# A change to a kernel

A Trainium2 kernel in Tile. Each change is traced through the code before it is run; then its result is given, and at the end why.

## The inputs

From the reference program:

~~~python
kernel_name = 'mk_gnn_ffn_d1_gnn_r16_c94e8f'
~~~

The reference program's inputs, by name, type and shape:

~~~text
x: float32 [3125, 768]
src: int32 [50000]
dst: int32 [50000]
L0_gnn_W1: float32 [768, 768]
L0_gnn_a_src1: float32 [8, 96]
L0_gnn_a_dst1: float32 [8, 96]
L0_gnn_b1: float32 [768]
L0_gnn_W2: float32 [768, 768]
L0_gnn_a_src2: float32 [1, 768]
L0_gnn_a_dst2: float32 [1, 768]
L0_gnn_b2: float32 [768]
L0_ffn_router_w: float32 [8, 768]
L0_ffn_probe_w: float32 [24, 768]
L0_ffn_router_emb: float32 [8, 24]
L0_ffn_fatigue: float32 [8]
L0_ffn_energy: float32 [8]
L0_ffn_w_fast1: float32 [8, 768, 192]
L0_ffn_w_slow1: float32 [8, 768, 192]
L0_ffn_h_fast1: float32 [8, 768, 192]
L0_ffn_m_gate1: float32 [8]
L0_ffn_b1: float32 [8, 192]
L0_ffn_w_fast2: float32 [8, 192, 768]
L0_ffn_w_slow2: float32 [8, 192, 768]
L0_ffn_h_fast2: float32 [8, 192, 768]
L0_ffn_m_gate2: float32 [8]
L0_ffn_b2: float32 [8, 768]
~~~

## The kernel

This version passes the check below. Parts that the changes do not touch are left out, as marked.

~~~python
import math
from contextlib import ExitStack
import numpy as np
import concourse.bass as bass
import concourse.tile as tile
from concourse import mybir
F32 = mybir.dt.float32
F16 = mybir.dt.float16
I32 = mybir.dt.int32
I16 = mybir.dt.int16
AF = mybir.ActivationFunctionType
OP = mybir.AluOpType
AX = mybir.AxisListType
PSUM = bass.MemoryType.PSUM
DRAM = bass.MemoryType.DRAM
N = 3125
C = 768
E = 50000
NT = 25
NP = NT * 128
OFF = 28
EC = 391
GT = 8
NG = 49
NTL = NG * GT
WIN = 64
YW = WIN + 8 * (GT - 1)
H1 = 8
HS = 97 * H1
RW1 = 16 + 2 * HS
RW2 = 16 + 2 * C
# ... lines 32 to 37 stand in the diff
RR = 41
def window(g):
    d = 3 + 46 * math.sqrt((g + 0.5) / NG * (1 - (g + 0.5) / NG))
    lo = max(0, OFF - 2 * math.ceil(d / 2))
    return lo, min(WIN, OFF + 2 * math.ceil((d + 8) / 2))
def constants():
    p = np.arange(128)
    c16 = np.zeros((128, 448 + MT), np.float16)
    c16[:, :128] = np.eye(128)
    c16[:, 128:192] = np.arange(64)
# ... lines 48 to 54 stand in the diff
    c32[:, 137] = p >= OFF
    c32[:, 138] = p < N + OFF - 128 * (NT - 1)
# ... lines 57 to 69 stand in the diff
    nc = tc.nc
    V, A, T, G, SY = nc.vector, nc.scalar, nc.tensor, nc.gpsimd, nc.sync
    es = ExitStack()
    with es:
        per = es.enter_context(tc.tile_pool(name="per", bufs=1))
        dram = es.enter_context(tc.tile_pool(name="dram", bufs=1, space=DRAM))
        pstack = es.enter_context(ExitStack())
        gnn = pstack.enter_context(tc.tile_pool(name="gnn", bufs=1, side="right"))
        qstack = pstack.enter_context(ExitStack())
        g1 = qstack.enter_context(tc.tile_pool(name="g1", bufs=1, side="right"))
        def dtile(name, shape, dt):
            if name in a:
                return a[name]
            return dram.tile(shape, dt, name=name)
# ... lines 84 to 90 stand in the diff
        iota128 = c16[:, 320:448]
        iota56h = c16[:, 448:]
        idf = c32[:, 0:128]
        iota8 = c32[:, 128:136]
        rev128 = c32[:, 136:137]
        vfirst = c32[:, 137:138]
# ... lines 97 to 103 stand in the diff
        def flag(kind=0):
            nflag[kind] += 1
            return flg[:, kind, nflag[kind] - 1:nflag[kind]]
        idx = gnn.tile([128, NTL], I32)
        drel = gnn.tile([128, NTL], F16)
        alall = g1.tile([128, NT, 16], F32)
        almh = g1.tile([128, NT + 1, 2, 16], F16)
        shift = g1.tile([128, 8, 2, 128], F16)
# ... lines 112 to 120 stand in the diff
        rf = per.tile([128, 6, RR], F32)
        lnb = gnn.tile([128, 2], F32)
        def rsqrt_steps(out, var, t, scale, eps=1e-5):
            w = out.shape[1]
            v, y, u = t[:, 0, :w], t[:, 1, :w], t[:, 2, :w]
            V.tensor_scalar(v, var, eps, None, op0=OP.add)
            yield
            V.tensor_scalar(u.bitcast(I32), v.bitcast(I32), 1, None, op0=OP.logical_shift_right)
            yield
            V.tensor_scalar(y.bitcast(I32), u.bitcast(I32), -1.0, float(0x5f3759df), op0=OP.mult, op1=OP.add)
            yield
            for r in range(3):
                V.scalar_tensor_tensor(u, y, -0.5, y, op0=OP.mult, op1=OP.mult)
                yield
                V.tensor_tensor(u, u, v, op=OP.mult)
                yield
                V.scalar_tensor_tensor(y, u, 1.5, y, op0=OP.add, op1=OP.mult)
                yield
            V.tensor_scalar(out, y, scale, None, op0=OP.mult)
            yield
        def rsqrt(*args):
            for _ in rsqrt_steps(*args):
                pass
        steps = []
        def tick(n=1):
            while steps and n > 0:
                try:
                    next(steps[0])
                    n -= 1
                except StopIteration:
                    steps.pop(0)
        def colmax(pool, pp, out, inp, w):
            ps = pp.tile([16, 128], F32, name="misc")
            T.transpose(ps[:w], inp, idf)
# ... lines 155 to 235 left out
        with ExitStack() as p1:
            one = p1.enter_context(tc.tile_pool(name="p1c", bufs=1))
            sb = p1.enter_context(tc.tile_pool(name="p1", bufs=2))
            pp = p1.enter_context(tc.tile_pool(name="p1p", bufs=1, space=PSUM))
# ... lines 240 to 245 left out
            mv = one.tile([128, NT, 2], F32)
            rs = one.tile([128, NT], F32)
            nm = one.tile([128, NT], F32)
            tn = one.tile([128, 3, 5], F32)
            def stats(i):
                st = sb.tile([128, 2, 6], F32, name="st")
# ... lines 252 to 254 left out
            def scale(i0, i1):
                yield from rsqrt_steps(rs[:, i0:i1], mv[:, i0:i1, 1], tn, 16.0)
                V.scalar_tensor_tensor(nm[:, i0:i1], mv[:, i0:i1, 0], -1.0, rs[:, i0:i1], op0=OP.mult, op1=OP.mult)
# ... lines 258 to 261 left out
                XN[i] = sb.tile([128, C], F32, name="xn")
# ... lines 263 to 266 left out
                XL[i] = sb.tile([128, C], F16, name="xl")
                (V if i < 2 else G).tensor_tensor(XL[i], XN[i], XH[i], op=OP.subtract)
            def transp(i):
                XT[i] = sb.tile([128, 2, 6, 128], F16, name="xT", bufs=4)
                for hl, s in ((0, XH.pop(i)), (1, XL.pop(i))):
                    pt = pp.tile([128, 6, 128], F16, name=f"pt{hl}")
# ... lines 273 to 277 left out
            def stage(src, eng=SY):
                w = sb.tile([128, C], F32, name="w1r", bufs=6)
                eng.dma_start(w[0:src.shape[0]], src)
                return w
# ... lines 282 to 293 left out
            def mm(i):
                PH[i] = ph = pp.tile([128, 1024], F32, name="ph", bufs=2)
                cols = ((0, 512), (512, C + 16 if i >= VL else C))
                for k in range(6):
                    xh, xl = XT[i][:, 0, k, :], XT[i][:, 1, k, :]
# ... lines 299 to 302 left out
            def mm_v():
                PH["v"] = pv = pp.tile([128, VL, 16], F32, name="misc")
                for i in range(VL):
                    for k in range(6):
                        xh, xl = XT[i][:, 0, k, :], XT[i][:, 1, k, :]
# ... lines 308 to 320 left out
            def prep_vf(k):
                w = w1r[k].rearrange("p (h c) -> p h c", h=H1)
                for j in range(2):
                    for h in range(H1):
                        vj = sb.tile([128, 96], F32, name="vj", bufs=4)
                        V.scalar_tensor_tensor(vj, w[:, h], 1.0, av[:, j, 96 * h:96 * h + 96], op0=OP.mult, op1=OP.mult,
                                               accum_out=vf[:, k, j, h:h + 1])
# ... lines 328 to 343 left out
            def prep_w2(k):
# ... lines 345 to 347 left out
                if k > 0:
# ... lines 349 to 352 left out
                    for j in range(2):
                        tm = sb.tile([128, C], F32, name="tm", bufs=1)
                        V.scalar_tensor_tensor(tm, w, 1.0, a2[:, j], op0=OP.mult, op1=OP.mult,
                                               accum_out=v2f[:, k, j:j + 1])
# ... lines 357 to 366 left out
            MW = {}
            S0 = [one.tile([128, 2, C], F32, name=f"s0{j}") for j in range(2)]
            def moe1(e, s):
# ... lines 370 to 374 left out
                r = MW["a", e]
                if s == 1:
                    G.dma_start(r[0], a["h_fast1"][e].rearrange("(k p) c -> p k c", p=128), accum_op=OP.add)
                if s == 2:
                    V.scalar_tensor_tensor(r[0], r[1], mgb[:, 0, e:e + 1], r[0], op0=OP.mult, op1=OP.add)
                    o = MW["ao"] = sb.tile([128, 6, 2, 192], F16, name="o1", bufs=1)
                    A.activation(o[:, :, 0], r[0], AF.Copy, scale=256.0)
                if s == 3:
                    o = MW["ao"]
                    V.scalar_tensor_tensor(o[:, :, 1], r[0], 256.0, o[:, :, 0], op0=OP.mult, op1=OP.subtract,
                                           accum_out=flag())
                if s == 4:
                    SY.dma_start(w1d[e][:, 0:W1W - 192], MW["ao"].rearrange("p k l c -> p (k l c)"))
            def moe2(e, s):
                if s == 0:
                    r = MW["b", e] = [S0[e % 2], sb.tile([128, 2, C], F32, name="s1")]
# ... lines 391 to 394 left out
                r = MW["b", e]
                if s == 1:
                    G.dma_start(r[0][0:96], a["h_fast2"][e].rearrange("(k p) c -> p k c", p=96), accum_op=OP.add)
                if s == 2:
                    V.scalar_tensor_tensor(r[0][0:96], r[1][0:96], mgb[0:96, 1, e:e + 1], r[0][0:96], op0=OP.mult,
                                           op1=OP.add)
                    o = MW["bo"] = sb.tile([97, 2, 2, C], F16, name="o2", bufs=1)
                    A.activation(o[:, :, 0], r[0][0:97], AF.Copy, scale=256.0)
                if s == 3:
                    o = MW["bo"]
# ... lines 405 to 411 stand in the diff
            def moe_bias(q, s):
                if s == 0:
                    for r in (0, 32):
                        SY.dma_start(bt[r:r + 1], a["fb1"][2 * q:2 * q + 2].rearrange("(o e) c -> o e c", o=1))
                else:
                    A.activation(bh, bt, AF.Copy, scale=256.0)
                    V.tensor_copy(br[0:1], bh[0:1])
                    V.scalar_tensor_tensor(br[32:33], bt[32:33], 256.0, bh[32:33], op0=OP.mult, op1=OP.subtract)
                    V.tensor_reduce(flag()[32:33], br[32:33], op=OP.add, axis=AX.XY)
                    SY.dma_start(w1d[2 * q:2 * q + 2].rearrange("e p c -> p e c")[:, :, W1W - 192:], br)
# ... lines 422 to 425 left out
            def router_w(s):
                if s == 0:
                    rw = RWP["w"] = sb.tile([128, C], F32, name="w1r", bufs=6)
                    pw = RWP["p"] = sb.tile([128, C], F32, name="w1r", bufs=6)
                    G.memset(rw[32:64], 2.0 ** -8)
# ... lines 431 to 434 left out
                else:
                    steps.append(router_steps())
            def router_steps():
# ... lines 438 to 442 left out
                V.tensor_reduce(n2[:, 0:1], q, op=OP.add, axis=AX.X)
# ... lines 444 to 453 left out
                pe_jobs.append(lambda: router_pe(0, q))
            def router_pe(s, q):
                rw, pw = RWP["w"], RWP["p"][0:24]
                ps = pp.tile([128, 512], F32, name="misc")
                pv = ps[:, 0:384].rearrange("p (k c) -> p k c", k=6)
                c0 = 384 * (s - 1)
                if s == 0:
                    T.transpose(ps[0:24, 0:8], q, idf[0:8, 0:8])
                elif s < 3:
                    T.matmul(ps[0:8, 0:384], RWP["et"], pw[:, c0:c0 + 384], start=True, stop=True)
                else:
                    for k in range(6):
                        T.transpose(pv[:, k, 0:RR], rw[0:RR, 128 * k:128 * k + 128], idf[0:RR, 0:RR])
                def after():
                    if s == 0:
                        RWP["et"] = one.tile([24, 8], F32, name="et")
                        V.tensor_copy(RWP["et"], ps[0:24, 0:8])
                    elif s < 3:
                        V.tensor_copy(rw[32:40, c0:c0 + 384], ps[0:8, 0:384])
                    else:
                        V.tensor_copy(rf, pv[:, :, 0:RR])
                        A.activation(rwh[:, :, 0], rf, AF.Copy, scale=256.0)
                        V.scalar_tensor_tensor(rwh[:, :, 1], rf, 256.0, rwh[:, :, 0], op0=OP.mult, op1=OP.subtract,
                                               accum_out=flag())
                    if s < 3:
                        pe_jobs.append(lambda: router_pe(s + 1, q))
# ... lines 480 to 497 stand in the diff
            def at(i, f, *args):
                jobs.setdefault(i, []).append((f, args))
            for e in range(8):
                i0 = 1 + 5 * e // 2
                for s in (4, 3, 2, 1, 0):
                    d = s + (s > 1)
                    at(i0 + d, moe1, e, s)
                    at(i0 + d + 1, moe2, e, s)
# ... lines 506 to 514 left out
            at(3, lambda: [SY.dma_start(a2[:, j], bc(a[n], C)) for j, n in enumerate(("a_src2", "a_dst2"))])
            at(2, edges, 0)
            at(6, edges, 1)
            with tc.manual_schedule():
                load_x(0)
                SY.dma_start(c16, a["c16"])
                V.memset(lnb, 0.0)
                A.activation(lnb, lnb, AF.Exp)
                w1r = [stage(a["W1"][128 * k:128 * k + 128, :], A) for k in range(6)]
                load_x(1)
                for j, nm_ in enumerate(("a_src1", "a_dst1")):
# ... lines 526 to 528 left out
                SY.dma_start(c32, a["c32"])
# ... lines 530 to 573 left out
                for i in range(NT + 3):
# ... lines 575 to 617 left out
                    for f, args in sorted(jobs.get(i, []), key=lambda x: -x[1][-1] if x[1] else 0):
# ... lines 619 to 622 left out
                V.tensor_reduce(mx[:, 0:8], alall[:, :, 0:8].rearrange("p i h -> p h i"), op=OP.max, axis=AX.X)
                V.tensor_reduce(mx[:, 8:16], alall[:, :, 0:8].rearrange("p i h -> p h i"), op=OP.min, axis=AX.X)
# ... lines 625 to 629 left out
                V.tensor_scalar(sp, sp, 64.0 * 11.0, None, op0=OP.is_gt)
                V.tensor_reduce(flag(1), sp, op=OP.add, axis=AX.X)
                alm = one.tile([128, NT, 16], F32)
                V.tensor_copy(alm[:, :, 0:8], alall[:, :, 8:16])
                V.tensor_tensor(alm[:, :, 8:16], alall[:, :, 8:16], M1[:, None, 0:8].to_broadcast([128, NT, 8]), op=OP.add)
                V.scalar_tensor_tensor(alm[:, :, 8:16], alm[:, :, 8:16], 0.2, alm[:, :, 8:16], op0=OP.mult, op1=OP.max)
                A.activation(almh[:, 0:NT, 0], alm, AF.Copy)
                V.scalar_tensor_tensor(almh[:, 0:NT, 1], alm, 1.0, almh[:, 0:NT, 0], op0=OP.mult, op1=OP.subtract,
                                       accum_out=flag())
# ... lines 639 to 642 left out
        if upto == 1:
            return
        gstack = es.enter_context(ExitStack())
        gp = gstack.enter_context(tc.tile_pool(name="gp", bufs=1))
        mid = gstack.enter_context(tc.tile_pool(name="mid", bufs=1))
        big = gp.tile([128, 8 * (W1W + W2W)], F16, name="big")
        GB = []
        for j in range(3):
# ... lines 651 to 657 stand in the diff
        rgt = mid.tile([128, 3, NT], F32)
        rse = mid.tile([128, 8], F32)
        al2 = mid.tile([128, NT, 2], F32)
        done = set()
        lock = [False]
        def tiles(b):
            return min(GT, EC - GT * b)
        def item(f, name, need=None, xt=False):
# ... lines 666 to 669 left out
        def pop(q):
            for j, f in enumerate(q):
                need, name = getattr(f, "need", None), getattr(f, "name", None)
                if getattr(f, "xt", False) and lock[0]:
                    continue
                if need is None or need in done or need[1] < 0:
                    q.pop(j)()
                    done.add(name)
                    return True
            return False
        def front(lp, pp, tab, rw, H, moving, sbufs, share=False):
# ... lines 681 to 683 left out
            def gather(b, t):
                G.indirect_dma_start(out=GB[b % 3][:, t, 0:rw].bitcast(I32), out_offset=None, in_=tab,
                                     in_offset=bass.IndirectOffsetOnAxis(ap=idx[:, GT * b + t:GT * b + t + 1], axis=0))
            def oh(b):
                o = OH[b] = lp.tile([128, GT, 64], F16, name="oh")
                V.tensor_tensor(o, iota64[:, None, :].to_broadcast([128, GT, 64]),
                                drel[:, GT * b:GT * b + GT, None].to_broadcast([128, GT, 64]), op=OP.is_equal)
                MK[b] = lp.tile([128, GT, 64], I16, name="mk", bufs=3)
                A.activation(MK[b], o, AF.Copy, scale=-1.0)
            def tr(b):
                ps = pp.tile([128, 512], F32, name="pt")
                pt = ps.bitcast(F16)[:, 0:512].rearrange("p (j c) -> p j c", j=4)
                if share:
                    EE[b] = ps[:, 256:]
                o = OH.pop(b)
                for j in range(GT // 2):
                    T.transpose(pt[:, j, :], o[:, 2 * j:2 * j + 2, :].rearrange("p t d -> p (t d)"), idh)
                OT[b] = lp.tile([128, GT // 2, 128], F16, name="oT")
                A.activation(OT[b], pt, AF.Copy)
# ... lines 703 to 740 left out
        with ExitStack() as l1:
            lp = l1.enter_context(tc.tile_pool(name="l1", bufs=2))
            one = l1.enter_context(tc.tile_pool(name="l1c", bufs=1))
            pp = l1.enter_context(tc.tile_pool(name="l1p", bufs=1, space=PSUM))
# ... lines 745 to 758 left out
            def alx(m):
                ps = pp.tile([128, 512], F32, name="e")
# ... lines 761 to 792 left out
            def flip(i):
                RP[i] = pp.tile([128, 2, 512], F32, name="R")
                for h in range(H1):
                    T.transpose(RP[i][:, h // 4, 97 * (h % 4):97 * (h % 4) + 97], QY[i][:, h].rearrange("p u c -> p (u c)"),
                                idf[0:97, 0:97])
                QY.pop(i)
            bg = []
            def pair(i):
# ... lines 801 to 817 left out
                def d3(j):
                    V.scalar_tensor_tensor(q.t, q.e, 1.0, A2b[:, j], op0=OP.mult, op1=OP.mult,
                                           accum_out=al2[:, i, j:j + 1])
                def d4():
                    V.scalar_tensor_tensor(tb[:, 16 + C:], q.e, 1.0, tb[:, 16:16 + C], op0=OP.mult, op1=OP.subtract,
                                           accum_out=flag())
# ... lines 824 to 831 left out
            with tc.manual_schedule():
# ... lines 833 to 835 left out
                for it in range(-2, NG + 1):
                    on = lambda d: 0 <= it + d < NG
# ... lines 838 to 885 left out
        def drive(gen, bg):
            def run():
                try:
                    bg[next(gen)].append(run)
                except StopIteration:
                    pass
            return run
        LS = []
        for ph in range(2):
# ... lines 895 to 899 left out
            q.ei = mid.tile([128, m], I32, name=f"ei{ph}")
            LS.append(q)
        def lists(one, bank, ph):
            n, m, L = (PA, NT)[ph], (MA, MT - MA)[ph], LS[ph]
# ... lines 904 to 931 left out
            src, dst = 0, 1
            d = 1
            while d < n + 1:
                V.tensor_copy(tot[:, dst, 0:d], tot[:, src, 0:d])
                V.tensor_tensor(tot[:, dst, d:], tot[:, src, d:], tot[:, src, :n + 1 - d], op=OP.add)
                src, dst = dst, 3 - src - dst if src + dst != 3 else 0
# ... lines 938 to 1033 left out
        with ExitStack() as l2a:
            pp = l2a.enter_context(tc.tile_pool(name="l2q", bufs=1, space=PSUM))
# ... lines 1036 to 1052 left out
            V.scalar_tensor_tensor(ah[:, 0:NT, 1], alm, 1.0, ah[:, 0:NT, 0], op0=OP.mult, op1=OP.subtract,
                                   accum_out=flag())
            ps = pp.tile([128, 8, 128], F32)
# ... lines 1056 to 1064 left out
        with ExitStack() as l2:
# ... lines 1066 to 1080 left out
            pp = l2.enter_context(tc.tile_pool(name="l2p", bufs=1, space=PSUM))
# ... lines 1082 to 1088 left out
            def smm2(b, t):
                c0, c1 = window(b)
                if t == 0:
                    Y[b] = pp.tile([128, 2, 512], F32, name="Y", bufs=2)
                    for j in range(2):
                        T.matmul(Y[b][:, j, 0:(4, 3)[j] * YW], zero, c16[:, 0:(4, 3)[j] * YW], start=True, stop=False,
# ... lines 1095 to 1106 left out
            bg = [[], [], [], [], []]
            LG = 3
            Q = {}
            def pair(i):
                q = Q[i] = K()
                def w2mm(k0):
                    if k0 == 0:
                        q.ps = pp.tile([128, 1024], F32, name="X")
                    for k in range(k0, k0 + 3):
                        for j, (y, l) in enumerate(((YH[i], 0), (YH[i], 1), (YL[i], 0))):
                            for n0, n1 in ((0, 512), (512, C)):
                                T.matmul(q.ps[:, n0:n1], y[:, k, :], w2[:, k, l, n0:n1], start=(k == 0 and j == 0),
                                         stop=(k == 5 and j == 2))
                    if k0 == 0:
                        done.add(("half", i))
                    else:
                        bg[1].insert(0, item(x1, ("x1", i), ("ln", i - LG - 2)))
                def x1():
# ... lines 1125 to 1138 stand in the diff
                    for j in range(g, h):
                        bg[1].append(Q[j].ln)
                        bg[1].append(Q[j].lo)
                def ln():
                    q.n = lp.tile([128, C], F32, name="xn", bufs=1)
                    A.activation(q.n, q.x, AF.Identity, scale=rs2[:, i:i + 1], bias=nm2[:, i:i + 1])
                    q.t = lp.tile([128, 2 * C], F16, name="xr")
                    A.activation(q.t[:, 0:C], q.n, AF.Copy)
                def lo():
                    V.tensor_tensor(q.t[:, C:], q.n, q.t[:, 0:C], op=OP.subtract)
                    SY.dma_start(tab3[128 * i:128 * i + 128, :], q.t.bitcast(I32))
                    q.T = lp.tile([128, 12, 128], F16, name="xT")
                    bg[2].append(item(lambda: tr(0), None, None, True))
                    bg[2].append(item(lambda: tr(6), ("tr", i), None, True))
                q.ln, q.lo = item(ln, ("ln", i), ("tr", i - 3)), item(lo, ("lo", i), ("rtr", i - 2))
                def tr(k0):
                    pt = pp.tile([128, 6, 128], F16, name="xt")
                    for k in range(6):
                        T.transpose(pt[:, k, :], q.t[:, 128 * (k0 + k):128 * (k0 + k) + 128], idh)
                    A.activation(q.T[:, k0:k0 + 6], pt, AF.Copy)
                    if k0:
                        bg[4].append(item(rtr, ("rtr", i), None, True))
                def rtr():
                    r = pp.tile([128, 512], F32, name="xt")
                    for k in range(6):
                        for j, (xl, hl) in enumerate(((0, 0), (0, 1), (6, 0))):
                            T.matmul(r[:, 0:RR], q.T[:, k + xl, :], rwh[:, k, hl], start=(k == 0 and j == 0),
                                     stop=(k == 5 and j == 2))
                    A.activation(rt[:, i], r[:, 0:RR], AF.Copy)
                    if i == PA - 1:
                        bg[3].append(drive(first(), bg))
                bg[0].append(item(lambda: w2mm(0), None, ("x1", i - 1)))
                bg[0].append(item(lambda: w2mm(3), ("w2", i), ("half", i)))
            def epi2(u):
# ... lines 1173 to 1180 left out
                if u < NG:
                    y = Y.pop(u)
                    n = lp.tile([128, 7, 64], F32, name="n")
                    for j, k0, k1 in ((0, 0, 4), (1, 4, 7)):
                        yv = y[:, j, 0:(k1 - k0) * YW].rearrange("p (k c) -> p k c", c=YW)
                        V.tensor_tensor(n[:, k0:k1], yv[:, :, 0:64], cy[:, k0:k1], op=OP.add)
                        A.activation(CY[u % 2][:, k0:k1, 0:YW - 64], yv[:, :, 64:], AF.Copy)
# ... lines 1188 to 1190 left out
                lo, hi = OFF if u == 0 else 0, N + OFF - 64 * NG if u == NG else 64
                V.tensor_scalar(rz[:, 0], n[:, 6], 1e-30, None, op0=OP.max)
                V.tensor_reduce(zm[:, u:u + 1], n[:, 6, lo:hi], op=OP.min, axis=AX.X)
                V.reciprocal(rz[:, 1], rz[:, 0])
                yn = lp.tile([128, 6, 64], F32, name="yn", bufs=1)
                V.tensor_tensor(yn, n[:, 0:6], rz[:, 1, None, :].to_broadcast([128, 6, 64]), op=OP.mult)
                A.activation(YH[i][:, :, s], yn, AF.Copy)
                def low():
                    V.scalar_tensor_tensor(YL[i][:, :, s], yn, 1.0, YH[i][:, :, s], op0=OP.mult, op1=OP.subtract,
                                           accum_out=flag())
                    if par == 0:
                        bg[1].insert(0, lambda: V.tensor_tensor(XB[i], XB[i], b2b, op=OP.add))
                    else:
                        pair(i)
                bg[1].insert(0, low)
            q3 = one.tile([128, NT, 24], F32)
            tn3 = one.tile([128, 3, NT], F32)
            gn = route_const(mid, tn3, q3)
# ... lines 1209 to 1220 stand in the diff
                        f.gather(b, t)
                for it in range(-2, NG + 2):
                    on = lambda d: 0 <= it + d < NG
                    def some(k, n):
                        while n > 0 and pop(bg[k]):
                            n -= 1
                    def part(t0, t1):
                        for t in range(t0, t1):
                            if on(0) and t < tiles(it):
# ... lines 1230 to 1237 stand in the diff
                    tick(1)
                    if 0 <= it - 1 <= NG:
                        epi2(it - 1)
                    tick(1)
                    if on(1):
                        f.wb(it + 1)
                    tick(1)
                    if on(2):
                        f.oh(it + 2)
                    if on(1):
                        f.wc(it + 1)
                    tick(1)
                    if on(1):
                        f.build(it + 1)
                    some(0, 1)
                    if on(2):
                        f.tr(it + 2)
# ... lines 1255 to 1267 left out
                    some(3, 1)
                    if on(2):
                        f.ex(it + 2)
                while any(bg) or steps:
                    tick(3)
                    pop_any = [pop(bg[k]) for k in (0, 0, 1, 2, 1, 2, 1, 4, 3)]
                    assert any(pop_any) or steps
            k = one.tile([128, 1], F32)
# ... lines 1276 to 1282 stand in the diff
            return
        pstack.close()
        with ExitStack() as m:
            one = m.enter_context(tc.tile_pool(name="moc", bufs=1))
            sb = m.enter_context(tc.tile_pool(name="mo", bufs=2))
            pp = m.enter_context(tc.tile_pool(name="mop", bufs=1, space=PSUM))
            on16 = one.tile([128, 128], F16)
# ... lines 1290 to 1389 stand in the diff
        bad = per.tile([128, 1], I32)
        with ExitStack() as m:
            one = m.enter_context(tc.tile_pool(name="fl", bufs=1))
            pp = m.enter_context(tc.tile_pool(name="flp", bufs=1, space=PSUM))
            k = one.tile([128, NFL], F32)
            V.tensor_scalar(k, flg[:, 0], -1e30, None, op0=OP.is_gt)
            V.scalar_tensor_tensor(k, flg[:, 0], 1e30, k, op0=OP.is_lt, op1=OP.mult)
            b2 = one.tile([128, 3], F32)
            V.tensor_reduce(b2[:, 0:1], k, op=OP.add, axis=AX.X)
            V.tensor_scalar(b2[:, 0:1], b2[:, 0:1], float(NFL), None, op0=OP.is_lt)
            V.tensor_reduce(b2[:, 1:2], flg[:, 1], op=OP.max, axis=AX.X)
            V.tensor_scalar(b2[:, 1:2], b2[:, 1:2], 0.5, None, op0=OP.is_gt)
            bh = one.tile([128, 1], F16)
            V.tensor_tensor(bh, b2[:, 0:1], b2[:, 1:2], op=OP.add)
            ps = pp.tile([128, 1], F32)
            T.matmul(ps, ones, bh, start=True, stop=True)
            V.tensor_copy(bad, ps)
        bv = nc.values_load(bad[0:1, 0:1], min_val=0, max_val=256)
        with tc.If(bv > 0):
            slow(tc, a, dram, c16, c32, rf, route, rsqrt)
def slow(tc, a, dram, c16, c32, rf, route, rsqrt):
    nc = tc.nc
    V, A, T, G, SY = nc.vector, nc.scalar, nc.tensor, nc.gpsimd, nc.sync
    iota128 = c16[:, 320:448]
    idf = c32[:, 0:128]
    sh = dram.tile([NP, C + 8], F32, name="sh")
    sd = dram.tile([NP, 8], F32, name="sd")
    sv = dram.tile([NP, C], F32, name="sv")
    sx = dram.tile([NP, C], F32, name="sx")
    sn = dram.tile([NP, C], F32, name="sn")
    sr = dram.tile([NP, RR], F32, name="sr")
    sg = dram.tile([NP, 8], F32, name="sg")
# ... lines 1422 to 1424 left out
        SY.dma_start(x, bass.AP(tensor=t.tensor, offset=t.offset, ap=[[0, 128], [1, n]]))
        return x
    def norm(sb, x, scale):
        st = sb.tile([128, 2, 6], F32, name="st")
        V.bn_stats(st[:, 0], x[:, 0:384])
        V.bn_stats(st[:, 1], x[:, 384:768])
        mv = sb.tile([128, 2], F32, name="mv")
        V.bn_aggr(mv, st)
        tn = sb.tile([128, 3, 1], F32, name="tn")
        rs = sb.tile([128, 1], F32, name="rs")
# ... lines 1435 to 1438 left out
    def transposed(sb, pp, x):
        pt = pp.tile([128, 8, 128], F32, name="pt")
        for k in range(6):
            T.transpose(pt[:, k], x[:, 128 * k:128 * k + 128], idf)
        xT = sb.tile([128, 6, 128], F32, name="xT")
        V.tensor_copy(xT, pt[:, 0:6])
        return xT
    def project(src, W, As, Ad, H, ln):
        with ExitStack() as m:
            one = m.enter_context(tc.tile_pool(name="so", bufs=1))
            sb = m.enter_context(tc.tile_pool(name="ss", bufs=1))
            pp = m.enter_context(tc.tile_pool(name="sp", bufs=1, space=PSUM))
# ... lines 1451 to 1453 left out
            with tc.For_i(0, NT, 1) as i:
# ... lines 1455 to 1457 left out
                xT = transposed(sb, pp, n)
# ... lines 1459 to 1473 left out
    def gat(H, bias, last):
        D = C // H
        with ExitStack() as m:
            one = m.enter_context(tc.tile_pool(name="so", bufs=1))
            sb = m.enter_context(tc.tile_pool(name="ss", bufs=1))
            pp = m.enter_context(tc.tile_pool(name="sp", bufs=1, space=PSUM))
# ... lines 1480 to 1484 left out
            with tc.For_i(0, NT, 1) as b:
# ... lines 1486 to 1488 left out
                with tc.For_i(0, EC, 1) as t:
# ... lines 1490 to 1540 left out
                    ps = pp.tile([128, 1024], F32, name="ps")
# ... lines 1542 to 1572 left out
    with ExitStack() as m:
        one = m.enter_context(tc.tile_pool(name="so", bufs=1))
        sb = m.enter_context(tc.tile_pool(name="ss", bufs=1))
        pp = m.enter_context(tc.tile_pool(name="sp", bufs=1, space=PSUM))
        rf256 = one.tile([128, 6, RR], F32)
        V.tensor_scalar(rf256, rf, 256.0, None, op0=OP.mult)
        with tc.For_i(0, NT, 1) as i:
# ... lines 1580 to 1583 left out
            xT = transposed(sb, pp, n)
# ... lines 1585 to 1590 left out
        rt = one.tile([128, NT, RR], F32)
# ... lines 1592 to 1596 left out
        V.tensor_tensor(ge, ge, q, op=OP.add)
        SY.dma_start(sg.rearrange("(i p) c -> p i c", p=128), ge)
    with ExitStack() as m:
        one = m.enter_context(tc.tile_pool(name="so", bufs=1))
        sb = m.enter_context(tc.tile_pool(name="ss", bufs=1))
        pp = m.enter_context(tc.tile_pool(name="sp", bufs=1, space=PSUM))
# ... lines 1603 to 1617 left out
        with tc.For_i(0, NT, 1) as i:
# ... lines 1619 to 1625 left out
            xT = transposed(sb, pp, n)
            for e in range(8):
                hp = pp.tile([96, 2, 256], F32, name="hp")
# ... lines 1629 to 1635 left out
                yp = pp.tile([128, 1024], F32, name="yp")
# ... lines 1637 to 1683 left out
~~~

## The check

Each version is built for the chip and then run in the instruction-level simulator with its race detector on. The run must end, and the outputs must be finite and agree with the reference within bounds. A version can fail by a data race, a semaphore race, a deadlock, NaN or inf, wrong values, a read of memory that it has not written, or a refusal by the build. The simulator fills memory that was never written with NaN and refuses most reads of bytes that still belong to an earlier tile. Tile gives a tile its slot at its first write; tiles of one tag take their slots in the order in which the code first writes them, while other ready work may be reordered; a deadlock over slots is found when the kernel is built.

## Change 1, to the kernel above

~~~diff
--- before.py
+++ after.py
@@ -32,6 +32,7 @@
 GW = RW1 + 32
 MT = 56
 PA = 15
+LT = 21
 MA = -(-(2 * (128 * PA - OFF) - 8 * 127) // 128)
 W1W = 6 * 2 * 192 + 192
 W2W = 4 * C
@@ -48,7 +49,7 @@
     c16[:, 192:320] = p[:, None] < p[None, :]
     c16[:, 320:448] = p
     c16[:, 448:] = np.arange(MT)
-    c32 = np.zeros((128, 139 + MT + NT + 3 * NTL), np.float32)
+    c32 = np.zeros((128, 139 + MT + NT), np.float32)
     c32[:, :128] = np.eye(128)
     c32[:, 128:136] = np.arange(8)
     c32[:, 136] = 128 - p
@@ -57,13 +58,13 @@
     c32[:, 139:139 + MT] = np.arange(MT)
     c32[:, 139 + MT:139 + MT + NT] = 31 - np.arange(NT)
     w = np.repeat(np.array([window(g) for g in range(NG)]), GT, axis=0)
-    b = 139 + MT + NT
-    c32[:, b:b + NTL] = 8 * np.arange(NTL) - OFF
-    c32[:, b + NTL:b + 2 * NTL] = w[:, 0]
-    c32[:, b + 2 * NTL:] = w[:, 1] - 1
+    ce = np.zeros((128, 3 * NTL), np.float32)
+    ce[:, :NTL] = 8 * np.arange(NTL) - OFF
+    ce[:, NTL:2 * NTL] = w[:, 0]
+    ce[:, 2 * NTL:] = w[:, 1] - 1
     j, s, q, d = np.meshgrid(np.arange(8), np.arange(2), np.arange(2), np.arange(64), indexing="ij")
     shift = ((16 * j + 8 * q + d - 128 * s).reshape(1, -1) == p[:, None]).astype(np.float16)
-    return {"c16": c16, "c32": c32, "shift": shift}
+    return {"c16": c16, "c32": c32, "ce": ce, "shift": shift}
 class K:
     pass
 def build(tc, a, upto=99):
@@ -84,7 +85,7 @@
         tab1 = dtile("tab1", [NP, RW1 // 2], I32)
         tab2 = dtile("tab2", [NP, RW2 // 2], I32)
         c16 = per.tile([128, 448 + MT], F16)
-        c32 = per.tile([128, 139 + MT + NT + 3 * NTL], F32)
+        c32 = per.tile([128, 139 + MT + NT], F32)
         idh = c16[:, 0:128]
         iota64 = c16[:, 128:192]
         tril = c16[:, 192:320]
@@ -97,7 +98,6 @@
         vlast = c32[:, 138:139]
         iota56 = c32[:, 139:139 + MT]
         rev25 = c32[:, 139 + MT:139 + MT + NT]
-        base, wlo, whi = (c32[:, 139 + MT + NT + NTL * j:139 + MT + NT + NTL * j + NTL] for j in range(3))
         NFL = 256
         flg = per.tile([128, 2, NFL], F32)
         nflag = [0, 0]
@@ -112,9 +112,9 @@
         A2b = g1.tile([128, 2, C], F32)
         ones = per.tile([128, 128], F16)
         zero = gnn.tile([128, 128], F16)
-        rwh = gnn.tile([128, 6, 2, RR], F16)
+        rwh = per.tile([128, 6, 2, RR], F16)
         w1d = dram.tile([8, 128, W1W], F16, name="w1d")
-        w2d = dram.tile([8, 97, W2W], F16, name="w2d")
+        w2d = dram.tile([8, 512, C], F16, name="w2d")
         w2b = dram.tile([6, 128, 2 * C], F16, name="w2b")
         v2d = dram.tile([2, C], F32, name="v2d")
         tab3 = dtile("tab3", [NP, C], I32)
@@ -405,7 +405,11 @@
                     V.scalar_tensor_tensor(o[:, :, 1], r[0][0:97], 256.0, o[:, :, 0], op0=OP.mult, op1=OP.subtract,
                                            accum_out=flag()[0:97])
                 if s == 4:
-                    SY.dma_start(w2d[e], MW["bo"].rearrange("p k l c -> p (k l c)"))
+                    o = MW["bo"]
+                    for l in range(2):
+                        SY.dma_start(w2d[e, 192 * l:192 * l + 192].rearrange("(k p) c -> p k c", p=96), o[0:96, :, l])
+                    SY.dma_start(w2d[e, 384:448], o[32:96, 1, 0])
+                    SY.dma_start(w2d[e, 448:450].rearrange("(o l) c -> o l c", o=1), o[96:97, 0])
             bt = one.tile([64, 2, 192], F32)
             bh = one.tile([64, 2, 192], F16)
             br = one.tile([128, 2, 192], F16)
@@ -480,18 +484,20 @@
                 after_pe.append(after)
             dst = one.tile([128, NTL], I32)
             dstf = one.tile([128, NTL], F32)
+            ce = one.tile([128, 3, NTL], F32)
             def edges(s):
                 if s == 0:
                     SY.dma_start(dst, a["dst"])
+                    SY.dma_start(ce.rearrange("p a b -> p (a b)"), a["ce"])
                     SY.dma_start(idx, a["src"])
                     SY.dma_start(shift.rearrange("p a b c -> p (a b c)"), a["shift"])
                 else:
                     V.tensor_scalar(idx, idx, float(OFF), None, op0=OP.add)
                     V.tensor_copy(dstf, dst)
-                    V.tensor_tensor(dstf, dstf, base, op=OP.subtract)
+                    V.tensor_tensor(dstf, dstf, ce[:, 0], op=OP.subtract)
                     V.tensor_copy(drel, dstf)
                     d2 = one.tile([128, NTL], F32, name="d2")
-                    for j, (w, o) in enumerate(((wlo, OP.is_lt), (whi, OP.is_gt))):
+                    for j, (w, o) in enumerate(((ce[:, 1], OP.is_lt), (ce[:, 2], OP.is_gt))):
                         V.tensor_tensor(d2, dstf, w, op=o)
                         V.tensor_reduce(flag(1), d2, op=OP.max, axis=AX.X)
             jobs = {}
@@ -651,7 +657,7 @@
             g = big[:, j * GT * GW:(j + 1) * GT * GW].rearrange("p (t c) -> p t c", t=GT)
             G.memset(g[:, :, RW1:], 0.0)
             GB.append(g)
-        w2s = big[0:97, 0:8 * W2W].rearrange("p (e c) -> p e c", e=8)
+        w2s = big[:, 0:8 * W2W].rearrange("p (e k c) -> p e k c", e=8, k=4)
         w1s = big[:, 8 * W2W:].rearrange("p (e c) -> p e c", e=8)
         rt = mid.tile([128, NT, RR], F32)
         roh = mid.tile([128, 2, NT, 8], F32)
@@ -1125,14 +1131,15 @@
                     q.x = lp.tile([128, C], F32, name="x1", bufs=LG + 2)
                     V.scalar_tensor_tensor(q.x, q.ps[:, 0:C], 2.0 ** -14, XB.pop(i), op0=OP.mult, op1=OP.add)
                     SY.dma_start(out[128 * i:128 * i + 128, :], q.x)
-                    bg[1].append(stats)
+                    if i < LT:
+                        bg[1].append(stats)
                 def stats():
                     st = lp.tile([128, 2, 6], F32, name="st")
                     V.bn_stats(st[:, 0], q.x[:, 0:384])
                     V.bn_stats(st[:, 1], q.x[:, 384:768])
                     V.bn_aggr(mv2[:, i], st)
-                    if (i % LG == LG - 1 and i < 21) or i > 20:
-                        steps.append(scale(i // LG * LG if i < 21 else i, i + 1))
+                    if i % LG == LG - 1:
+                        steps.append(scale(i // LG * LG, i + 1))
                 def scale(g, h):
                     yield from rsqrt_steps(rs2[:, g:h], mv2[:, g:h, 1], tn2, 16.0)
                     V.scalar_tensor_tensor(nm2[:, g:h], mv2[:, g:h, 0], -1.0, rs2[:, g:h], op0=OP.mult, op1=OP.mult)
@@ -1209,12 +1216,15 @@
             def first():
                 yield from route_part(one, rt, gn, tn3, q3, roh, rgt, 0, PA)
                 yield from lists(one, lambda: pp.tile([128, 512], F32, name="xt"), 0)
-            def last():
-                for e, w in [(0, 1), (5, 2), (6, 2), (7, 2)] + [(e, 1) for e in range(1, 8)] + [(e, 2) for e in range(5)]:
+            def load_w(*todo):
+                for w, e in todo:
                     if w == 1:
                         G.dma_start(w1s[:, e], w1d[e])
                     else:
-                        G.dma_start(w2s[:, e], w2d[e])
+                        G.dma_start(w2s[:, e, 0:3], w2d[e, 0:384].rearrange("(k p) c -> p k c", p=128))
+                        G.dma_start(w2s[0:66, e, 3], w2d[e, 384:450])
+            loads = {NG - 2: [(2, 5), (2, 6)], NG - 1: [(1, 0), (1, 1), (2, 7), (1, 2)],
+                     NG: [(2, 0), (2, 1), (1, 3), (2, 2), (1, 4), (2, 3), (1, 5), (2, 4), (1, 6), (1, 7)]}
             with tc.manual_schedule():
                 for b in range(3):
                     for t in range(tiles(b)):
@@ -1230,8 +1240,7 @@
                                 smm2(it, t)
                             if on(3) and t < tiles(it + 3):
                                 f.gather(it + 3, t)
-                    if it == NG:
-                        last()
+                    load_w(*loads.get(it, []))
                     part(0, GT)
                     if on(1):
                         f.wa(it + 1)
@@ -1276,7 +1285,7 @@
             V.tensor_reduce(k, zm, op=OP.min, axis=AX.X)
             V.tensor_scalar(flag(1), k, 4.0, None, op0=OP.is_lt)
         if "d_rt" in a:
-            SY.dma_start(a["d_rt"], rt)
+            SY.dma_start(a["d_rt"][:, 0:LT], rt[:, 0:LT])
             SY.dma_start(a["d_al2"], al2)
             SY.dma_start(a["d_flg2"], flg.rearrange("p a b -> p (a b)"))
         if upto == 3:
@@ -1290,100 +1299,153 @@
             G.memset(on16, 0.0)
             G.memset(on16[0:1], 16.0)
             G.memset(on16[32:33], 16.0)
-            HT, S1 = [], []
+            H3 = []
             for j in range(2):
-                h = one.tile([97, 2, 2, 128], F16, name=f"HT{j}")
-                G.memset(h, 0.0)
-                G.memset(h[96:97, 0, 0], 64.0)
-                HT.append(h)
-            for j in range(3):
-                h = one.tile([128, W1W + 32], F16, name=f"S1{j}")
-                G.memset(h[:, W1W:], 0.0)
-                S1.append(h)
+                x = one.tile([128, 640], F16, name=f"H3{j}")
+                G.memset(x[:, 576:], 0.0)
+                G.memset(x[:, 576:578], 64.0)
+                H3.append(x)
             yp = pp.tile([128, 2, C], F32, name="yp")
             q3 = one.tile([128, NT, 24], F32)
             tn3 = one.tile([128, 3, NT], F32)
-            XG, S2, XT2 = {}, {}, {}
+            XG, S1, S2, XT2, HP, HT, REG = {}, {}, {}, {}, {}, {}, {}
             def lst(t):
                 return (LS[0], t, 128 * PA) if t < MA else (LS[1], t - MA, NP)
             def gather(t):
                 L, u, R = lst(t)
-                XG[t] = sb.tile([128, 2 * C], F16, name="xg", bufs=7)
+                XG[t] = sb.tile([128, 2 * C], F16, name="xg", bufs=4)
                 G.indirect_dma_start(out=XG[t].bitcast(I32), out_offset=None, in_=tab3[0:R],
                                      in_offset=bass.IndirectOffsetOnAxis(ap=L.idg[:, u:u + 1], axis=0))
-            def stage(t):
+            def stage1(t):
                 L, u, R = lst(t)
-                S2[t] = sb.tile([97, W2W], F16, name="s2", bufs=4)
-                r = V.value_load(L.ei[0:1, u:u + 1], min_val=0, max_val=7)
-                V.tensor_copy(S1[t % 3][:, 0:W1W], w1s[:, bass.ds(r, 1), :].rearrange("p a b -> p (a b)"))
-                V.tensor_copy(S2[t], w2s[:, bass.ds(r, 1), :].rearrange("p a b -> p (a b)"))
+                REG[t] = V.value_load(L.ei[0:1, u:u + 1], min_val=0, max_val=7)
+                S1[t] = sb.tile([128, W1W], F16, name="s1")
+                V.tensor_copy(S1[t], w1s[:, bass.ds(REG[t], 1), :].rearrange("p a b -> p (a b)"))
+            def stage2(t):
+                S2[t] = sb.tile([128, 4, C], F16, name="s2", bufs=3)
+                r = bass.ds(REG.pop(t), 1)
+                V.tensor_copy(S2[t][:, 0:3], w2s[:, r, 0:3].rearrange("p a k c -> p (a k) c"))
+                V.tensor_copy(S2[t][0:66, 3], w2s[0:66, r, 3].rearrange("p a c -> p (a c)"))
+            def flip(dst, src):
+                pt = pp.tile([128, 16, 128], F16, name="pt")
+                for k in range(12):
+                    T.transpose(pt[:, k + (2 if k > 5 else 0), :], src[:, 128 * k:128 * k + 128], idh)
+                A.activation(dst[:, 0:6], pt[:, 0:6], AF.Copy)
+                A.activation(dst[:, 6:12], pt[:, 8:14], AF.Copy)
             def tr(t):
-                pt = pp.tile([128, 16, 128], F16, name="pt")
-                xg = XG.pop(t)
-                for k in range(12):
-                    T.transpose(pt[:, k + (2 if k > 5 else 0), :], xg[:, 128 * k:128 * k + 128], idh)
                 XT2[t] = sb.tile([128, 12, 128], F16, name="xT")
-                A.activation(XT2[t][:, 0:6], pt[:, 0:6], AF.Copy)
-                A.activation(XT2[t][:, 6:12], pt[:, 8:14], AF.Copy)
+                flip(XT2[t], XG.pop(t))
             def mm1(t):
-                hp = pp.tile([128, 2, 256], F32, name="hp", bufs=2)
-                s1, xT = S1[t % 3], XT2.pop(t)
-                for c in range(2):
-                    for k in range(6):
-                        for j, (hl, xl) in enumerate(((0, 0), (0, 6), (1, 0))):
-                            o = (2 * k + hl) * 192 + 96 * c
-                            T.matmul(hp[:, c, 0:128], s1[:, o:o + 128], xT[:, k + xl, :], start=(k == 0 and j == 0),
-                                     stop=False)
-                    o = 12 * 192 + 96 * c
-                    T.matmul(hp[:, c, 0:128], s1[:, o:o + 128], on16, start=False, stop=True)
-                rl = sb.tile([96, 2, 128], F32, name="rl")
-                A.activation(rl, hp[0:96, :, 0:128], AF.Relu, scale=2.0 ** -9)
-                hq = sb.tile([96, 2, 128], F32, name="hq")
+                HP[t] = pp.tile([128, 512], F32, name="hp", bufs=2)
+                hp, s1, xT = HP[t][:, 0:192], S1.pop(t), XT2.pop(t)
+                for k in range(6):
+                    for j, (xl, hl) in enumerate(((0, 0), (0, 1), (6, 0))):
+                        o = (2 * k + hl) * 192
+                        T.matmul(hp, xT[:, k + xl, :], s1[:, o:o + 192], start=(k == 0 and j == 0), stop=False)
+                T.matmul(hp, on16, s1[:, 12 * 192:], start=False, stop=True)
+            def act(t):
+                rl = sb.tile([128, 192], F32, name="rl")
+                A.activation(rl, HP[t][:, 0:192], AF.Relu, scale=2.0 ** -9)
+                hq = sb.tile([128, 192], F32, name="hq")
                 V.tensor_tensor(hq, rl, rl, op=OP.mult)
-                ht = HT[t % 2]
-                A.activation(ht[0:96, 0], hq, AF.Copy)
-                V.scalar_tensor_tensor(ht[0:96, 1], hq, 1.0, ht[0:96, 0], op0=OP.mult, op1=OP.subtract,
-                                       accum_out=flag()[0:96])
+                h3 = H3[t % 2]
+                A.activation(h3[:, 0:384].rearrange("p (l c) -> p l c", l=2), hq[:, None, :].to_broadcast([128, 2, 192]), AF.Copy,
+                             accum_out=flag())
+                G.tensor_tensor(h3[:, 384:576], hq, h3[:, 0:192], op=OP.subtract)
+            def htr(t):
+                ps = HP.pop(t).bitcast(F16)[:, 384:].rearrange("p (k c) -> p k c", k=5)
+                for k in range(5):
+                    T.transpose(ps[:, k, :], H3[t % 2][:, 128 * k:128 * k + 128], idh)
+                HT[t] = sb.tile([128, 5, 128], F16, name="ht")
+                A.activation(HT[t], ps, AF.Copy)
             def mm2(t):
                 L, u, R = lst(t)
-                y, ht, s2 = yp[:, t % 2], HT[t % 2], S2.pop(t)
+                y, ht, s2 = yp[:, t % 2], HT.pop(t), S2.pop(t)
                 cs = ((0, 512), (512, C)) if t % 2 == 0 else ((0, 256), (256, C))
-                for c in range(2):
-                    for j, (hl, wl) in enumerate(((0, 0), (0, 1), (1, 0))):
-                        for n0, n1 in cs:
-                            o = (2 * c + wl) * C
-                            T.matmul(y[:, n0:n1], ht[:, hl, c, :], s2[:, o + n0:o + n1], start=(c == 0 and j == 0),
-                                     stop=(c == 1 and j == 2))
-                ys = sb.tile([128, C], F32, name="ys", bufs=4)
+                for j, (k, w, r) in enumerate(((0, 0, 128), (1, 1, 128), (2, 2, 128), (3, 0, 128), (4, 3, 66))):
+                    for n0, n1 in cs:
+                        T.matmul(y[:, n0:n1], ht[0:r, k, :], s2[0:r, w, n0:n1], start=(j == 0), stop=(j == 4))
+                ys = sb.tile([128, C], F32, name="ys")
                 A.activation(ys, y, AF.Copy, scale=L.gs[:, u:u + 1])
                 G.indirect_dma_start(out=out[0:R], out_offset=bass.IndirectOffsetOnAxis(ap=L.idm[:, u:u + 1], axis=0),
                                      in_=ys, in_offset=None, compute_op=OP.add, bounds_check=R - 1, oob_is_err=False)
+            mv = one.tile([128, NT - LT, 2], F32)
+            rs = one.tile([128, NT - LT], F32)
+            nm = one.tile([128, NT - LT], F32)
+            tn = one.tile([128, 3, NT - LT], F32)
+            def norm_tail():
+                X = []
+                for j in range(NT - LT):
+                    x = sb.tile([128, C], F32, name="xl", bufs=NT - LT)
+                    SY.dma_start(x, out[128 * (LT + j):128 * (LT + j) + 128, :])
+                    X.append(x)
+                yield 3
+                for j in range(NT - LT):
+                    st = sb.tile([128, 2, 6], F32, name="st")
+                    V.bn_stats(st[:, 0], X[j][:, 0:384])
+                    V.bn_stats(st[:, 1], X[j][:, 384:768])
+                    V.bn_aggr(mv[:, j], st)
+                    yield 3
+                for _ in rsqrt_steps(rs, mv[:, :, 1], tn, 16.0):
+                    yield 2
+                V.scalar_tensor_tensor(nm, mv[:, :, 0], -1.0, rs, op0=OP.mult, op1=OP.mult)
+                yield 3
+                for j in range(NT - LT):
+                    n = sb.tile([128, C], F32, name="xn", bufs=1)
+                    A.activation(n, X[j], AF.Identity, scale=rs[:, j:j + 1], bias=nm[:, j:j + 1])
+                    t = sb.tile([128, 2 * C], F16, name="xr", bufs=1)
+                    A.activation(t[:, 0:C], n, AF.Copy)
+                    yield 3
+                    V.tensor_tensor(t[:, C:], n, t[:, 0:C], op=OP.subtract)
+                    i = LT + j
+                    SY.dma_start(tab3[128 * i:128 * i + 128, :], t.bitcast(I32))
+                    yield 3
+                    xT = sb.tile([128, 12, 128], F16, name="xTt", bufs=1)
+                    flip(xT, t)
+                    yield 3
+                    r = pp.tile([128, 512], F32, name="rt")
+                    for k in range(6):
+                        for j2, (xl, hl) in enumerate(((0, 0), (0, 1), (6, 0))):
+                            T.matmul(r[:, 0:RR], xT[:, k + xl, :], rwh[:, k, hl], start=(k == 0 and j2 == 0),
+                                     stop=(k == 5 and j2 == 2))
+                    A.activation(rt[:, i], r[:, 0:RR], AF.Copy)
+                    yield 3
             def second():
+                yield from norm_tail()
                 yield from route_part(one, rt, gn, tn3, q3, roh, rgt, PA, NT)
                 yield from lists(one, lambda: pp.tile([128, 512], F32, name="rt"), 1)
             with tc.manual_schedule():
-                bg = [[], [], [], [], []]
-                bg[3].append(drive(second(), bg))
+                gen = second()
+                todo = [True]
+                def more(n):
+                    while n > 0 and todo:
+                        n -= 1
+                        try:
+                            while next(gen) == 2 and n % 1:
+                                pass
+                        except StopIteration:
+                            todo.clear()
                 for t in range(-6, MT):
                     on = lambda d: 0 <= t + d < MT
-                    def more(n):
-                        for _ in range(n):
-                            for k in (4, 3):
-                                if bg[k]:
-                                    bg[k].pop(0)()
-                                    break
                     if on(6):
                         if t + 6 == MA:
                             more(1000)
                         gather(t + 6)
+                    if on(3):
+                        stage1(t + 3)
+                    if on(3):
+                        tr(t + 3)
+                    if t > -3:
+                        more(2)
                     if on(2):
-                        tr(t + 2)
+                        mm1(t + 2)
+                        act(t + 2)
                     if on(1):
-                        mm1(t + 1)
+                        htr(t + 1)
+                    if on(1):
+                        stage2(t + 1)
                     if on(0):
                         mm2(t)
-                    if on(3):
-                        stage(t + 3)
                     if t > -3:
                         more(2)
         gstack.close()
~~~

### Trace

**Step 1. The diff by hunk.**
- `LT = 21`; `c32` loses 3*NTL columns, which become the input and tile `ce`, loaded in `edges(0)` and read in `edges(1)`.
- `rwh` moves from `gnn` to `per`; `w2d` becomes [8,512,C].
- `moe2` step 4 writes `w2d` with four DMAs. `w2s` becomes [128,8,4,C].
- Layer 2 runs stats only for i<21. `load_w` spreads weight loads over it=47,48,49.
- The MoE section: `XG` bufs 4, `S1` and `S2` split, `mm1` with tokens on partitions, `act`, `htr` into HP's bank, `mm2` with five K blocks, `norm_tail`, and a new `more`.

**Step 2. `ce`.** Are the bytes there before `V.tensor_tensor(dstf, dstf, ce[:, 0]...)`? The DMA is in job 2 and the read in job 6, on a tracked tile. Row order (base, lo, hi) matches `ce[:, 0]`, `ce[:, 1]`, `ce[:, 2]`, and the tile's 3*392 columns equal the array's. The host code that passes constants is left out, but `constants()` returns the key. In `slow`, the printed uses of `c32` stop at `idf`.

**Step 3. `w2d` layout.** `o` is [97,2,2,C], with hidden row 96k+p. Rows 0..191 hold high weights and 192..383 low weights. Rows 384..447 come from `o[32:96, 1, 0]`, hidden 96+32=128 to 191, high. Rows 448 and 449 are the bias high and low from partition 96, k=0. Reading back, `w2s[:, e, 0:3]` takes rows 0..383 with p=128, and `w2s[0:66, e, 3]` takes 384..449. Rows 450..511 are neither written nor read.

**Step 4. `mm2` arithmetic.** H3 columns are 0:192 high, 192:384 high again, 384:576 low, 576:578 = 64. Blocks 0,1,2 against w 0,1,2 give high×high over 192 rows and high×low over 192. Block 3 (low 0..127) uses w 0, the high rows 0..127. Block 4 is low 128..191 plus two constants, against the 66 rows of w 3. All three products and 64*(bias hi+lo) appear once, as in the old form.

**Step 5. `mm1` scale and shape.** `T.matmul(hp, xT[:, k + xl, :], s1[:, o:o + 192])` gives [token,192]. The pairs are (hi,hi),(hi,lo),(lo,hi). The bias is `on16` as stationary against `s1[:, 12*192:]`, 192 columns; its rows 0 and 32 carry 16. Relu at 2^-9 gives 8h, squared 64h², the scale the constant 64 expects.

**Step 6. PSUM.** Banks: yp 6144 B = 3, pt 4096 B = 2, hp 2, rt 1: eight exactly. Does `htr` disturb hp? `HP.pop(t).bitcast(F16)[:, 384:]` is 640 halves, bytes 768..2047, after the 192 fp32 values. The transposes clear the bank's bits, as the Trainium skill's PSUM page says of 2-byte transposes, but that slot's accumulation group has stopped and `act` has read it. Each 128-column fp16 run is even and 4-byte aligned. For odd t, y starts at fp32 768; the segments 768..1023 and 1024..1535 stay in banks 1 and 2. The even t's upper segment shares bank 1, but its group is complete when the next one's start clears bits, and its ACT read precedes in a tracked tensor.

**Step 7. Slots in the loop.** At t=-3, `gather(3)` takes the fourth XG slot, then `tr(0)` reads. At t=-2, `gather(4)` needs slot 0, whose reader was issued the trip before. S1: `stage1(t+3)` with t+2 live, two slots. XT2: the same. HP: `mm1(t+2)` with t+1 live; t was drained by `htr(t)` one trip earlier. HT holds t and t+1, S2 at most that in three. H3 alternates: `act(t+2)` reuses the buffer `htr(t)` read a trip before. At t=55 only `mm2(55)` remains, its HT and S2 made at t=54. Every slot wait points backward in code order, so no cycle forms.

**Step 8. Legality of new operands.** `G.tensor_tensor(h3[:, 384:576], hq, h3[:, 0:192])` touches SBUF only. `A.activation(... to_broadcast([128, 2, 192]) ..., accum_out=flag())` has equal shapes, and the accumulator goes to an fp32 flag column; the flag count matches the old one per t. Register-offset copies: `w2s[:, r, 0:3].rearrange("p a k c -> p (a k) c")` merges a size-1 dim of stride 3072 with k of stride 768, count 3. The strides would not fold if a were larger; for size 1 the address is well defined. The old merge had matching strides, so printed code does not settle whether the view helper objects. This stays a build risk. The `REG` value lives over two trips, at most three at once.

**Step 9. `load_w` against GB.** GB1 is elements 12800..25599, GB2 25600..38399. At it=47, (2,5),(2,6) write 15360..21503, in GB1, last used by b=46. At it=48, w1 0..2 write 24576..32063 and (2,7) 21504..24575, in GB1 and GB2; b=47 is finished and b=48 sits in GB0. At it=49 the remainder follows `smm2` of 48. All sixteen pairs appear: w2 5,6,7,0..4 and w1 0..7. No late gather lands, as b=48 was gathered at it=45.

**Step 10. Layer-2 gates.** `x1` for i=24 needs ("ln",19), which still runs since 19<21. Groups of three end at 20, so 21 tiles are normed wholly. x1's fifth-back slot holder has run `ln`. `first` is triggered by i=14. Nothing printed waits on ln 21 or more.

**Step 11. `norm_tail`.** X reads `out` rows 2688..3199 at t=-2, before any accumulate; lists below MA scatter only into `out[0:1920]`. MA = ceil(2768/128)=22, and `more(1000)` runs at t=16 before `gather(22)`, so the `tab3` tail and `LS[1]` are written before gathers with R=NP. `n % 1` is 0, so each call advances once; steps grow by some forty. xn, xr and xTt have one slot, each reader issued before the next write. `rwh` survives `pstack.close()` in `per`; `rt[:, 21:25]` is written before `route_part(PA, NT)`. tn with width 4 fits `rsqrt_steps`.

**Step 12. SBUF.** Old MoE pools: about 85.8 KB for the changed tiles. New: xg 12288, s1 9984, s2 18432, xT 6144, rl+hq 3072, ht 2560, ys 6144, xl 12288, xn+xr+xTt 9216, H3 2560, small ones: about 83 KB, with `per` smaller by 3720. In phase one `ce` offsets the `c32` cut.

**Step 13. Weighing.** No data, ordering or slot fault was found. The riskiest new access is the `out` and `tab3` traffic of the tail beside running scatters, closed by `if t + 6 == MA: more(1000)` and R=1920 for the first list. What remains is the size-1 merge, a possible build refusal. A pass is forecast.

Verdict before the run: it passes the check (chance of passing: 77 in 100).

### Result

The version passed the check.

## Why change 1 passed

A near version produced NaN or inf:

~~~text
NonfiniteError: big_2757 has 1 nan elements, 0.00025431315104166663%
~~~

From that version to this one:

~~~diff
--- before.py
+++ after.py
@@ -1324,6 +1324,7 @@
             def stage2(t):
                 S2[t] = sb.tile([128, 4, C], F16, name="s2", bufs=3)
-                V.tensor_copy(S2[t].rearrange("p k c -> p (k c)"),
-                              w2s[:, bass.ds(REG.pop(t), 1)].rearrange("p a k c -> p (a k c)"))
+                r = bass.ds(REG.pop(t), 1)
+                V.tensor_copy(S2[t][:, 0:3], w2s[:, r, 0:3].rearrange("p a k c -> p (a k) c"))
+                V.tensor_copy(S2[t][0:66, 3], w2s[0:66, r, 3].rearrange("p a c -> p (a c)"))
             def flip(dst, src):
                 pt = pp.tile([128, 16, 128], F16, name="pt")
~~~

The place most likely to break is the fourth K block of the expert weights. `load_w` fills it only by `G.dma_start(w2s[0:66, e, 3], w2d[e, 384:450])`, so partitions 66 to 127 of k=3 keep whatever `big` held. Expert slabs end at element 24576, inside the 38400 elements of the three gather buffers, so those bytes are old gathered rows.

The near version copied all of `w2s[:, bass.ds(REG.pop(t), 1)]`. Its message counts 1 NaN in `big_2757` as 0.000254313 %, that is 1 of 393216 = 128*3072: one expert's whole slab, the operand of that copy. A single NaN fits old data better than unwritten memory. Likely it is half of an fp32 word from a gathered row, read as fp16.

This version copies `S2[t][:, 0:3]` and `S2[t][0:66, 3]` separately. It reads exactly what `load_w` wrote, and `mm2` reads no more, since block 4 has r=66. The rule, from the message and code: in the simulator, the float operand that a `V.tensor_copy` reads may hold no non-finite element, even one that no later matmul uses. By the printed `mm2`, the near version's stray element would not reach an output. That is not run on a chip.

The trace in hindsight. Steps 3 and 4 match the 66 loaded rows with the 66 rows `mm2` reads. The copy between them was checked in step 8 only for its view; its row bound, the point where the near version failed, was never tested, and stale rows 66 to 127 in SBUF were never raised.

Step 11 is false in "each call advances once": `more(2)` advances the generator twice, `more(1000)` to its end. Its "some forty" is 35 yields in `norm_tail`. With four advances a trip from t=-2 to 15, 72 come before the drain, so its conclusion stands.

The result settles step 8's doubt: the size-1 merge builds. Step 2 rested partly on left-out host lines.

To carry over. When a buffer is reused and its last block is loaded on fewer partitions than the tile has, check that every copy in between, not only the final matmul, is bounded to the loaded partitions.
